# A change to a kernel

A Trainium2 kernel in raw Bass. Each change is traced through the code before it is run; then its result is given, and at the end why.

## The inputs

From the reference program:

~~~python
kernel_name = 'mk_pixart_resid_d2_seqx_r4_528a12'
~~~

The reference program's inputs, by name, type and shape:

~~~text
x: float32 [4, 512, 256]
ctx_1024: float32 [4, 64, 256]
condB_tau: float32 [4]
fside_BxS2_0: float32 [4, 64]
L0_xcond_Wq: float32 [256, 256]
L0_xcond_bq: float32 [256]
L0_xcond_Wk: float32 [256, 256]
L0_xcond_bk: float32 [256]
L0_xcond_Wv: float32 [256, 256]
L0_xcond_bv: float32 [256]
L0_xcond_Wo: float32 [256, 256]
L0_xcond_bo: float32 [256]
L0_ffn_W_r: float32 [256, 256]
L0_ffn_W_k: float32 [256, 256]
L0_ffn_W_v: float32 [256, 256]
L0_ffn_mu_r: float32 [256]
L0_ffn_mu_k: float32 [256]
L1_xcond_Wq: float32 [256, 256]
L1_xcond_bq: float32 [256]
L1_xcond_Wk: float32 [256, 256]
L1_xcond_bk: float32 [256]
L1_xcond_Wv: float32 [256, 256]
L1_xcond_bv: float32 [256]
L1_xcond_Wo: float32 [256, 256]
L1_xcond_bo: float32 [256]
L1_ffn_W1: float32 [8, 256, 1024]
L1_ffn_b1: float32 [8, 1024]
L1_ffn_W2: float32 [8, 1024, 256]
L1_ffn_b2: float32 [8, 256]
L1_ffn_Wr: float32 [256, 8]
L1_ffn_br: float32 [8]
~~~

## The kernel

This version passes the check below. Parts that the changes do not touch are left out, as marked.

~~~python
from contextlib import ExitStack
import concourse.bass as bass
from concourse import mybir
F32, BF16 = mybir.dt.float32, mybir.dt.bfloat16
I32, U32 = mybir.dt.int32, mybir.dt.uint32
ALU = mybir.AluOpType
ACT = mybir.ActivationFunctionType
AX_X = mybir.AxisListType.X
P = 128
B, L, S, D = 4, 512, 64, 256
H, E = 16, 16
C = D // P
JT = L // P
NT = B * JT
G = H // C
PAIRS = H // 2
VW = 2 * (E + 1)
X, FF = 8, 1024
# ... lines 19 to 21 left out
SLOTS = (2 * B * L - X) // P + X
SPARE = SLOTS - 2 * B * L // P
ROWS = X * REGION + SPARE * P
RW = D + 4
W1ST, W2ND, FIRST, TOKEN = range(D, RW)
PAIR = 2
TILES = PAIR * JT
HALVES = JT // 2
ATT = PAIR * JT
# ... lines 31 to 42 left out
BQ, BK, MU_R, MU_K = (0, 4), (2, 6), 8, 10
COLS = 12
def order_of_stages():
    out = []
    def turns(k, g):
        return [("turn", k, g, h) for h in range(HALVES)]
    def norms(k, g):
        return [("norm", k, g, j) for j in range(JT)]
    def attention(l, start, between):
        first, last = l * ATT, (l + 1) * ATT - 1
# ... lines 53 to 58 stand in the diff
                out.extend([("scores", n + 1), ("shift", n + 1), ("exp", n + 1)])
            else:
                out.extend(between.get(-1, []))
# ... lines 62 to 69 stand in the diff
    out.extend(norms(0, 0) + turns(0, 0) + [("queries", 0, 0), ("keys", 0, 0), ("keys", 0, 1)] + norms(0, 1))
# ... lines 71 to 78 stand in the diff
        if j:
# ... lines 80 to 89 stand in the diff
ADDED = {s: n for n, s in enumerate(x for x in ORDER if x[0] in ("project", "value"))}
class Signal:
    def __init__(self, sem, per):
        self.sem, self.per = sem, per
    def value(self, i, k):
        return i * self.per + k
def build(nc, x_in, ctx_in, tau_in, mats_in, cols_in, vecs_in, w1_in, w2_in, wr_in, out):
    routed = nc.dram_tensor("routed_rows", (ROWS, RW), F32, kind="Internal").ap()
    stack = ExitStack()
    with stack:
# ... lines 100 to 103 left out
        def sem(name):
            return stack.enter_context(nc.semaphore(name))
        def signal(name, per):
            return Signal(sem(name), per)
# ... lines 108 to 123 left out
        vbd = lent(2 * B * PAIRS, VW)
        keys = lent(2 * C, B * S)
# ... lines 126 to 130 left out
        xnT = lent(PAIR, C, L + 1)
# ... lines 132 to 135 left out
        xn = sb("xn", [P, TILES, RW])
# ... lines 137 to 147 left out
        cols = sb("cols", [P, COLS])
        omu = sb("omu", [P, 4])
        wr = sb("wr", [P, C, X])
        tau = sb("tau", [P, B])
# ... lines 152 to 161 left out
        r8 = sb("r8", [P, PAIR, 11, JT, X])
        r1 = sb("r1", [P, PAIR, 10, JT])
        ranks = sb("ranks", [P, PAIR, 2, JT, X])
        chosen = sb("chosen", [P, TILES, X], BF16)
# ... lines 166 to 168 left out
        token = sb("token", [P, NT])
        count = sb("count", [P, X])
        where_ = sb("where", [P, 2, TILES], U32)
# ... lines 172 to 175 left out
        xg = xn[:, 0, :]
# ... lines 177 to 181 left out
        slot_cols = sb("slot_cols", [P, SLOTS, RW - D])
        slot_w = sb("slot_w", [P, SLOTS, 3])
        slot_tok = sb("slot_tok", [P, 1], U32)
        iota_s = sb("iota_s", [P, SLOTS])
        ge = probs[:, 0:SLOTS * X].rearrange("p (s e) -> p s e", e=X)
        gen = probs[:, SLOTS * X:2 * SLOTS * X].rearrange("p (s e) -> p s e", e=X)
        tt = sb("tt", [P, 4, X])
        tti = sb("tti", [P, X], I32)
        st = sb("st", [P, 5, SLOTS])
        slot_row = sb("slot_row", [1, SLOTS], I32)
        slot_exp = sb("slot_exp", [1, SLOTS], I32)
        ps_t = [pb("ps_t0", 512), pb("ps_t1", 512)]
        ps_s = pb("ps_s", 1024)
        ps_p = pb("ps_p", 1024)
# ... lines 196 to 201 stand in the diff
        const_ready = sem("const_ready")
        const_step = sem("const_step")
        split_ready = sem("split_ready")
        pre_step = sem("pre_step")
        pre_mm = sem("pre_mm")
        pre_ev = sem("pre_ev")
        DVE_STEPS = 152
        dve_step = signal("dve_step", DVE_STEPS)
        pool_step = signal("pool_step", 24)
        mv_ready = signal("mv_ready", 24)
        rstd_ready = signal("rstd_ready", 24)
        xn_ready = signal("xn_ready", 32)
        turned = signal("turned", len(TURN))
        turn_read = signal("turn_read", len(TURN))
        q_done = signal("q_done", 2 * PAIR * C)
        q_out = signal("q_out", 2 * PAIR * C)
        kbd_ready = signal("kbd_ready", 2 * PAIR * C)
        s_done = signal("s_done", 2 * ATT * C)
        sub_done = signal("sub_done", 2 * ATT * C)
        exp_done = signal("exp_done", 2 * ATT * C)
        pt_done = signal("pt_done", 2 * ATT * C)
        pt_out = signal("pt_out", 2 * ATT * C)
        pv_done = signal("pv_done", 2 * ATT)
        on_done = signal("on_done", 2 * ATT)
# ... lines 226 to 232 stand in the diff
        rg_done = signal("rg_done", PAIR * 2)
        gate_done = signal("gate_done", PAIR * 2)
        val_done = signal("val_done", PAIR * JT)
        lsub_done = signal("lsub_done", PAIR)
        lexp_done = signal("lexp_done", PAIR)
        gap_done = signal("gap_done", PAIR)
        gexp_done = signal("gexp_done", PAIR)
        chosen_done = signal("chosen_done", PAIR)
        packed_done = signal("packed_done", PAIR)
        rows_free = [sem(f"rows_free{g}") for g in range(PAIR)]
        scattered = [signal(f"scattered{g}", 16 * 2 * JT) for g in range(PAIR)]
        passed = sem("passed")
# ... lines 245 to 262 left out
        def mixed(w, g, c):
            return (qT, kbd)[w][:, g, c, :]
        def kact(g, c):
            return xnT[:, g, c, 1:L + 1]
        def gate_of(g, half):
            return qT[:, g, half, :]
        def stage_of(own):
# ... lines 270 to 275 stand in the diff
                          w1_in[e].rearrange("(c p) f -> p c f", p=P)).then_inc(done, 16)
            eng.dma_start(experts[:, at + C * FF:at + EW].rearrange("p (k d) -> p k d", k=KF),
                          w2_in[e].rearrange("(k p) d -> p k d", p=P)).then_inc(done, 16)
        block = stack.enter_context(nc.Block())
        @block.sync
        def _(sp):
            sp.dma_start(ctxT, ctx_in.rearrange("(c p) (b s) -> p c b s", p=P, b=B)).then_inc(ld_ctx, 16)
            src = mats_in.rearrange("m (c p) n -> p (m c) n", p=P)
            x_tiles = x_in.rearrange("(t p) d -> p t d", p=P)
            sp.dma_start(x[:, 0:TILES, :], x_tiles[:, 0:TILES, :]).then_inc(ld_x[0], 16)
            sp.dma_start(mats[:, 0:FIRST_MATS * C, :], src[:, 0:FIRST_MATS * C, :]).then_inc(ld_mats, 16)
            sp.dma_start(mats[:, FIRST_MATS * C:, :], src[:, FIRST_MATS * C:, :]).then_inc(ld_more, 16)
            sp.dma_start(x[:, TILES:NT, :], x_tiles[:, TILES:NT, :]).then_inc(ld_x[1], 16)
            sp.wait_ge(split_ready, 3)
            for i in range(3):
                sp.dma_start(rows3[i:i + 1, :].rearrange("o (p k) -> o p k", k=VECW), vpart[:, i, :]).then_inc(ld_rows3, 16)
            sp.wait_ge(const_ready, 1)
            sp.dma_start(routed.rearrange("(n p) k -> p n k", p=P),
                         empty[:, :].unsqueeze(1).to_broadcast([P, ROWS // P, RW])).then_inc(ld_fill, 16)
            for e in range(EARLY):
                load_expert(sp, e, ld_early)
            def write_out(i):
                sp.wait_ge(x_done.sem, x_done.value(i, x_done.per))
                sp.dma_start(out[0:B * L, :].rearrange("(t p) d -> p t d", p=P)[:, bass.ds(i * TILES, TILES), :],
                             x[:, bass.ds(i * TILES, TILES), :]).then_inc(xout, 16)
            with sp.Fori(0, B // PAIR - 1) as i:
                write_out(i)
                for g in range(PAIR):
                    sp.wait_ge(scattered[g].sem, scattered[g].value(i, scattered[g].per))
                    sp.sem_inc(rows_free[g], 1)
# ... lines 306 to 324 stand in the diff
            pool.memset(fill, 0.0).then_inc(const_step, 1)
            pool.wait_ge(const_step, 1)
            pool.iota(fill[:, TOKEN:TOKEN + 1], [[0, 1]], base=B * L, channel_multiplier=1,
                      allow_small_or_imprecise_dtypes=True).then_inc(const_ready, 1)
# ... lines 329 to 334 left out
            pool.memset(xnT[:, :, :, 0:1], 0.0).then_inc(const_ready, 1)
# ... lines 336 to 340 left out
            pool.affine_select(out=mask[:, :], in_=mask[:, :], compare_op=ALU.is_ge, fill=0.0, base=0,
                               pattern=[[-E, G]], channel_multiplier=1).then_inc(const_step, 1)
            pool.wait_ge(const_step, 6)
            pool.affine_select(out=mask[:, :], in_=mask[:, :], compare_op=ALU.is_ge, fill=0.0, base=E - 1,
                               pattern=[[E, G]], channel_multiplier=-1).then_inc(const_step, 1)
# ... lines 346 to 348 left out
            pool.iota(iota_s[:, :], [[1, SLOTS]], base=0, channel_multiplier=0, allow_small_or_imprecise_dtypes=True).then_inc(const_ready, 1)
            pool.iota(token[:, :], [[P, NT]], base=0, channel_multiplier=1, allow_small_or_imprecise_dtypes=True).then_inc(const_ready, 1)
            pool.wait_ge(const_step, 7)
            for free in rows_free:
                pool.sem_inc(free, 1)
            for i in range(B // PAIR):
                at = slice(i * TILES, (i + 1) * TILES)
                pool.wait_ge(mv0_ready, (i + 1) * TILES)
                pool.tensor_scalar(rstd0[:, at], mv0[:, at, 1], EPS, None, ALU.add).then_inc(const_step, 1)
                pool.wait_ge(const_step, 8 + i)
                pool.tensor_tensor(rstd0[:, at], rstd0[:, at], halfneg[:, :].to_broadcast([P, TILES]), ALU.pow).then_inc(rstd0_ready, 1)
            pool.wait_ge(pre_ev, PRE_KEYS)
            with pool.Fori(0, B // PAIR) as i:
                def norm(k, g, j):
                    if k == 0:
                        return
                    t = g * JT + j
                    n = (k - 1) * TILES + t + 1
                    pool.wait_ge(mv_ready.sem, mv_ready.value(i, n))
                    pool.sem_inc(passed, 1)
                    pool.tensor_scalar(veps[:, t:t + 1], mv[:, t, 1:2], EPS, None, ALU.add).then_inc(pool_step.sem, 1)
                    pool.wait_ge(pool_step.sem, pool_step.value(i, n))
                    pool.tensor_tensor(rstd[:, t:t + 1], veps[:, t:t + 1], halfneg[:, :], ALU.pow).then_inc(rstd_ready.sem, 1)
                def block_diagonal_keys(l, g):
                    if l == 1:
                        pool.wait_ge(rg_done.sem, rg_done.value(i, 2 * (g + 1)))
                    for c in range(C):
                        pool.tensor_tensor(
                            kbd[:, g, c, :].rearrange("p (h s) -> p h s", h=G),
                            keys[:, l * C + c, bass.ds((i * PAIR + g) * S, S)].unsqueeze(1).to_broadcast([P, G, S]),
                            mask[:, :].unsqueeze(2).to_broadcast([P, G, S]), ALU.mult).then_inc(kbd_ready.sem, 1)
                def scatter(g, j):
                    if j == 0:
                        pool.wait_ge(packed_done.sem, packed_done.value(i, g + 1))
                        pool.sem_inc(passed, 1)
                        pool.wait_ge(ld_fill, 16)
                    t = g * JT + j
                    for k in range(2):
# ... lines 387 to 393 stand in the diff
                pool.sem_inc(passed, 1)
                pool.indirect_dma_start(out=out, out_offset=bass.IndirectOffsetOnAxis(ap=slot_tok[:, 0:1], axis=0),
                                        in_=ysb[:, :], in_offset=None, compute_op=ALU.add).then_inc(added, 16)
                pool.wait_ge(added, 16 * s + 16)
                pool.sem_inc(ysb_free, 1)
        @block.scalar
        def _(act):
# ... lines 401 to 411 stand in the diff
                    act.activation(to, ps_t[n % 2][:, 0:width], ACT.Copy).then_inc(turn_read.sem, 1)
                def turn(k, g, h):
                    copy_turned(TURN["turn", k, g, h], xnT[:, g, :, 1 + 2 * h * P:1 + 2 * (h + 1) * P], 2 * D)
                def turn_out(n):
                    copy_turned(TURN["turn_out", n], oT[:, n % 2, :, :], D)
                def queries(l, g):
                    for c in range(C):
                        n = (PAIR * l + g) * C + c + 1
                        act.wait_ge(q_done.sem, q_done.value(i, n))
                        act.activation(qT[:, g, c, :], (ps_w, ps_o)[c][:, :], ACT.Identity,
                                       bias=cols[:, BQ[l] + c:BQ[l] + c + 1]).then_inc(q_out.sem, 1)
                def exp(n):
                    for c in range(C):
# ... lines 425 to 427 left out
                        act.activation(probs[:, c * 512:(c + 1) * 512], shifted[:, c * 512:(c + 1) * 512],
                                       ACT.Exp).then_inc(exp_done.sem, 1)
# ... lines 430 to 436 left out
                def before(g):
                    act.wait_ge(turn_read.sem, turn_read.value(i, TURN["turn", 1, g, HALVES - 1] + 1))
                    for w in range(2):
                        for c in range(C):
                            act.activation(mixed(w, g, c), xnT[:, g, c, 0:L], ACT.Copy,
                                           scale=omu[:, 2 * (1 - w) + c:2 * (1 - w) + c + 1]).then_inc(prev_done.sem, 1)
                def key(g):
# ... lines 444 to 450 stand in the diff
                        act.wait_ge(rg_done.sem, rg_done.value(i, g * 2 + half + 1))
                        act.activation(gate_of(g, half), ps_p[:, half * 512:(half + 1) * 512], ACT.Tanh,
# ... lines 453 to 463 stand in the diff
                          "before": before, "key": key, "gate": gate, "logits": logits, "choose": choose,
                          "ranks": ranked})
            def xgT_out(n_done):
                act.wait_ge(xt_done, n_done)
# ... lines 468 to 476 left out
            with act.Fori(0, SLOTS - 2) as s:
# ... lines 478 to 482 left out
            act.wait_ge(ht_done, SLOTS - 1)
            gelu(SLOTS - 1, 0)
            gelu(SLOTS - 1, 1)
        @block.tensor
        def _(pe):
# ... lines 488 to 503 left out
            for l in range(2):
                for b in range(B):
                    bank = (ps_w, ps_o)[m % 2]
                    pe.wait_ge(pre_ev, PRE_KEYS - B + B * m if m < 2 else PRE_KEYS + 2 * (m - 1))
                    for k in range(C):
                        pe.matmul(bank[:, 0:D], ctxT[:, k, b, :], mat(WV[l], k), start=(k == 0), stop=False)
                    pe.matmul(bank[:, 0:D], ones3, rows3[:, BV[l]:BV[l] + D], start=False, stop=True).then_inc(pre_mm, 1)
# ... lines 511 to 516 stand in the diff
                    if bank in frees:
                        signal_, n = frees[bank]
                        pe.wait_ge(signal_.sem, signal_.value(i, n))
                def turn_bank(n):
                    if n >= 2:
                        pe.wait_ge(turn_read.sem, turn_read.value(i, n - 1))
# ... lines 523 to 530 left out
                def turn(k, g, h):
                    pe.wait_ge(xn_ready.sem, xn_ready.value(i, k * TILES + g * JT + 2 * h + 2))
                    transposed(TURN["turn", k, g, h], [xn[:, g * JT + 2 * h + m, 0:D] for m in range(2)])
                def queries(l, g):
                    pe.wait_ge(turn_read.sem, turn_read.value(i, TURN["turn", 2 * l, g, HALVES - 1] + 1))
                    for c in range(C):
                        n = (PAIR * l + g) * C + c + 1
                        wait_free("wo"[c])
                        for k in range(C):
                            mm = pe.matmul((ps_w, ps_o)[c][:, :], mat(WQ[l], k)[:, c * P:(c + 1) * P],
                                           xnT[:, g, k, 1:L + 1], start=(k == 0), stop=(k == C - 1))
                        mm.then_inc(q_done.sem, 1)
                        frees["wo"[c]] = (q_out, n)
                def scores(n):
                    l, g, j = n // ATT, n % ATT // JT, n % JT
# ... lines 546 to 558 left out
                def turn_probs(n):
                    if n == ATT:
# ... lines 561 to 568 left out
                def values(n):
                    l, g = n // ATT, n % ATT // JT
                    wait_free("o")
                    for a in range(PAIRS):
                        if a % (PAIRS // C) == 0:
                            pe.wait_ge(pt_out.sem, pt_out.value(i, n * C + a // (PAIRS // C) + 1))
                        mm = pe.matmul(ps_o[:, a * VW:(a + 1) * VW], probsT[:, a, :],
                                       vbd[:, bass.ds((i * PAIR + g) * PAIRS + (l * B * PAIRS + a), 1), :].rearrange("p a w -> p (a w)"),
# ... lines 577 to 579 left out
                def turn_out(n):
                    pe.wait_ge(on_done.sem, on_done.value(i, n + 1))
                    transposed(TURN["turn_out", n], [onorm])
                def project(n):
                    l = n // ATT
                    pe.wait_ge(turn_read.sem, turn_read.value(i, TURN["turn_out", n] + 1))
                    wait_free("w")
                    for k in range(C):
                        pe.matmul(ps_w[:, 0:D], oT[:, n % 2, k, :], mat(WO[l], k), start=(k == 0), stop=False)
# ... lines 589 to 595 stand in the diff
                        pe.wait_ge(relu_done.sem, relu_done.value(i, g * C))
                    for c in range(C):
                        for k in range(C):
                            mm = pe.matmul(ps_s[:, c * L:(c + 1) * L], mat(FK, k)[:, c * P:(c + 1) * P], mixed(0, g, k),
# ... lines 600 to 606 stand in the diff
                        pe.wait_ge(gate_done.sem, gate_done.value(i, g * 2))
                    for j in range(JT):
                        for k in range(C):
                            mm = pe.matmul(ps_p[:, j * D:(j + 1) * D], mixed(1, g, k)[:, j * P:(j + 1) * P], mat(FR, k),
                                           start=(k == 0), stop=(k == C - 1))
                        if j % 2:
                            mm.then_inc(rg_done.sem, 1)
                def value(g, j):
                    if j == 0:
                        pe.wait_ge(kact_done.sem, kact_done.value(i, (g + 1) * C))
                    wait_free("wo"[j % 2])
                    for k in range(C):
                        mm = pe.matmul((ps_w, ps_o)[j % 2][:, 0:D], kact(g, k)[:, j * P:(j + 1) * P], mat(FV, k),
                                       start=(k == 0), stop=(k == C - 1))
                    mm.then_inc(val_done.sem, 1)
                    frees["wo"[j % 2]] = (x_done, ADDED["value", g, j] + 1)
                def logits(g):
                    n = TURN["logits", g]
                    bank = turn_bank(n)
                    pe.wait_ge(turn_read.sem, turn_read.value(i, TURN["turn", 3, g, HALVES - 1] + 1))
                    for t in range(JT):
                        to = bank[:, t * X:(t + 1) * X]
                        for k in range(C):
                            pe.matmul(to, xnT[:, g, k, 1 + t * P:1 + (t + 1) * P], wr[:, k, :], start=(k == 0), stop=False)
                        mm = pe.matmul(to, ones3, rows3[:, BR:BR + X], start=False, stop=True)
                    mm.then_inc(turned.sem, 1)
                def ranked(g):
                    bank = turn_bank(TURN["ranks", g])
                    pe.wait_ge(chosen_done.sem, chosen_done.value(i, g + 1))
                    picks = chosen[:, g * JT:(g + 1) * JT, :].rearrange("p t e -> p (t e)")
                    pe.matmul(bank[:, 0:JT * X], tri[:, :], picks, start=True, stop=True)
                    pe.matmul(bank[:, JT * X:2 * JT * X], ones[:, :], picks, start=True, stop=True).then_inc(turned.sem, 1)
# ... lines 639 to 669 left out
            first = expert_of(0)
# ... lines 671 to 686 left out
            with pe.Fori(0, EARLY - 1) as s:
                steady(s)
            pe.wait_ge(ld_late, 32 * (X - 1 - EARLY))
            with pe.Fori(EARLY - 1, X - 2) as s:
                steady(s)
            pe.wait_ge(ld_last, 32)
            with pe.Fori(X - 2, SLOTS - 2) as s:
                steady(s)
            nxt = expert_of(SLOTS - 1)
            pe.wait_ge(gelu_done, 2 * SLOTS - 3)
            pe.wait_ge(xt_out, SLOTS)
            hidden(nxt, 0)
            pe.wait_ge(gelu_done, 2 * SLOTS - 2)
            hidden_transposed()
            hidden(nxt, 1)
            own = expert_of(SLOTS - 2)
            pe.wait_ge(ht_out, 2 * SLOTS - 2)
            pe.wait_ge(ps_y_free, SLOTS - 1)
            result(own)
            pe.wait_ge(gelu_done, 2 * SLOTS)
            hidden_transposed()
            own = expert_of(SLOTS - 1)
            pe.wait_ge(ht_out, 2 * SLOTS)
            pe.wait_ge(ps_y_free, SLOTS)
# ... lines 711 to 725 stand in the diff
            dve.tensor_copy(vpart[:, 1, :], vres[:, 0, :]).then_inc(split_ready, 1)
# ... lines 727 to 733 stand in the diff
                done[0] += TILES
# ... lines 735 to 744 stand in the diff
                    dve.wait_ge(pre_mm, n + 1)
                    for b in range(B):
                        dve.tensor_scalar(keys[:, l * C + c, b * S:(b + 1) * S], (ps_w, ps_o)[n % 2][:, b * S:(b + 1) * S],
                                          cols[:, BK[l] + c:BK[l] + c + 1], tau[:, b:b + 1], ALU.add, ALU.mult).then_inc(pre_ev, 1)
                    n += 1
            for l in range(2):
                for b in range(B):
                    dve.wait_ge(pre_mm, n + 1)
                    for q in range(2):
                        half = slice(q * S, (q + 1) * S)
                        at = (l * B + b) * PAIRS
                        to = vbd[half, at:at + PAIRS, q * (E + 1):q * (E + 1) + E]
# ... lines 757 to 762 stand in the diff
            dve.wait_ge(const_ready, 11)
            dve.wait_ge(rstd0_ready, B // PAIR)
            links = [0]
            def mark(ins):
                links[0] += 1
                ins.then_inc(dve_step.sem, 1)
                return links[0]
            def link(b, ins):
                n = mark(ins)
                dve.wait_ge(dve_step.sem, dve_step.value(b, n))
            with dve.Fori(0, B // PAIR) as i:
                links[0] = 0
                def tile_of(t):
                    return x[:, bass.ds(i * TILES + t, 1), :].rearrange("p t d -> p (t d)")
                def statistics(t):
                    dve.sem_inc(passed, 1)
                    link(i, dve.bn_stats(fstat[:, t, :], tile_of(t)))
                    dve.sem_inc(passed, 1)
                    dve.bn_aggr(mv[:, t, :], fstat[:, t, :]).then_inc(mv_ready.sem, 1)
                def norm(k, g, j):
                    t = g * JT + j
                    if k == 0:
                        dve.wait_ge(rows_free[g], i + 1)
                        mean, scale = mv0[:, bass.ds(i * TILES + t, 1), 0], rstd0[:, bass.ds(i * TILES + t, 1)]
                    else:
                        n = (k - 1) * TILES + t + 1
# ... lines 789 to 791 left out
                    dve.tensor_scalar(xn[:, t, 0:D], tile_of(t), mean, scale, ALU.subtract, ALU.mult).then_inc(xn_ready.sem, 1)
                def shift(n):
                    for c in range(C):
# ... lines 795 to 797 left out
                        link(i, dve.tensor_reduce(top, scores, AX_X, ALU.max))
                        if n:
                            dve.wait_ge(exp_done.sem, exp_done.value(i, (n - 1) * C + c + 1))
                        dve.tensor_tensor(shifted[:, c * 512:(c + 1) * 512].rearrange("p (h s) -> p h s", h=G), scores,
                                          top.unsqueeze(2).to_broadcast([P, G, S]), ALU.subtract).then_inc(sub_done.sem, 1)
                def values(n):
                    dve.wait_ge(pv_done.sem, pv_done.value(i, n + 1))
                    sums = ps_o[:, 0:PAIRS * VW].rearrange("p (h w) -> p h w", h=H)
                    link(i, dve.reciprocal(rsum[:, :], sums[:, :, E]))
                    dve.tensor_tensor(onorm[:, :].rearrange("p (h e) -> p h e", h=H), sums[:, :, 0:E],
                                      rsum[:, :].unsqueeze(2).to_broadcast([P, H, E]), ALU.mult).then_inc(on_done.sem, 1)
                def project(n):
                    t = n % ATT
                    dve.wait_ge(pr_done.sem, pr_done.value(i, n + 1))
                    dve.tensor_tensor(tile_of(t), tile_of(t), ps_w[:, 0:D], ALU.add).then_inc(x_done.sem, 1)
# ... lines 813 to 824 stand in the diff
                        dve.tensor_tensor(kact(g, c), kact(g, c), kact(g, c), ALU.mult).then_inc(kact_done.sem, 1)
                def value(g, j):
                    t = g * JT + j
                    dve.wait_ge(val_done.sem, val_done.value(i, t + 1))
                    dve.wait_ge(gate_done.sem, gate_done.value(i, g * 2 + j // 2 + 1))
                    link(i, dve.scalar_tensor_tensor(out=gated, in0=gate_of(g, j // 2)[:, j % 2 * D:(j % 2 + 1) * D], scalar=1.0,
                                                     in1=(ps_w, ps_o)[j % 2][:, 0:D], op0=ALU.add, op1=ALU.mult))
                    dve.scalar_tensor_tensor(out=tile_of(t), in0=gated, scalar=0.5, in1=tile_of(t),
                                             op0=ALU.mult, op1=ALU.add).then_inc(x_done.sem, 1)
                    dve.wait_ge(x_done.sem, x_done.value(i, ADDED["value", g, j] + 1))
                    statistics(t)
                def spread(a):
                    return a.unsqueeze(2).to_broadcast([P, JT, X])
                def along(a):
                    return a.unsqueeze(1).to_broadcast([P, JT, X])
                def pick(g, p, top, first, hot, t1, t2):
                    link(i, dve.tensor_reduce(r1[:, g, top], r8[:, g, p], AX_X, ALU.max))
                    link(i, dve.tensor_tensor(r8[:, g, t1], r8[:, g, p], spread(r1[:, g, top]), ALU.is_equal))
                    link(i, dve.scalar_tensor_tensor(out=r8[:, g, t2], in0=r8[:, g, t1], scalar=float(-X),
# ... lines 844 to 871 stand in the diff
                        mark(dve.tensor_tensor(r8[:, g, 8, t], ranks[:, g, 0, t], count[:, :], ALU.add))
                        link(i, dve.tensor_tensor(count[:, :], ranks[:, g, 1, t], count[:, :], ALU.add))
                    link(i, dve.tensor_tensor(r8[:, g, 9], r8[:, g, 8], along(region[:, :]), ALU.add))
                    for k in range(2):
                        link(i, dve.tensor_tensor(r8[:, g, 4 + k], r8[:, g, 9], r8[:, g, 3 + 4 * k], ALU.mult))
                        link(i, dve.tensor_reduce(r1[:, g, 3 + k], r8[:, g, 4 + k], AX_X, ALU.add))
                        link(i, dve.tensor_copy(where_[:, k, g * JT:(g + 1) * JT], r1[:, g, 3 + k]))
                    dve.sem_inc(packed_done.sem, 1)
                stage_of({"norm": norm, "shift": shift, "values": values, "project": project,
                          "mix": mix, "key": key, "value": value, "choose": choose, "places": places})
                assert links[0] == DVE_STEPS, links[0]
            done[0] = 0
            def tstep(ins):
                done[0] += 1
                ins.then_inc(tab_step, 1)
                dve.wait_ge(tab_step, done[0])
            def over_slots(a):
                return a.unsqueeze(1).to_broadcast([P, SLOTS, X])
            tstep(dve.tensor_scalar(tt[:, 0, :], count[:, :], float(P - 1), None, ALU.add))
# ... lines 891 to 895 left out
            tstep(dve.tensor_tensor_scan(tt[:, 3, :], tt[:, 2, :], tt[:, 1, :], 0.0, ALU.mult, ALU.add))
            tstep(dve.tensor_tensor(ge, iota_s[:, :].unsqueeze(2).to_broadcast([P, SLOTS, X]),
                                    over_slots(tt[:, 3, :]), ALU.is_ge))
            tstep(dve.tensor_reduce(st[:, 0, :], ge, AX_X, ALU.add))
# ... lines 900 to 905 left out
            dve.tensor_scalar(slot_row[:, :], st[0:1, 3, :], float(P), None, ALU.mult).then_inc(tables, 1)
            dve.tensor_copy(slot_exp[:, :], st[0:1, 4, :]).then_inc(tables, 1)
            dve.sem_inc(ps_y_free, 1)
            dve.sem_inc(ysb_free, 1)
# ... lines 910 to 922 left out
            def weigh(s):
                dve.wait_ge(wi_out, s + 1)
                expert = st[:, 4, bass.ds(s, 1)]
                for k, (col, test) in enumerate([(0, ALU.is_equal), (1, ALU.not_equal)]):
                    dve.tensor_scalar(column(slot_w, s, k), column(slot_cols, s, FIRST - D), expert,
                                      column(slot_cols, s, col), test, ALU.mult).then_inc(tab_step, 1)
                dve.wait_ge(tab_step, SLOT_STEPS * s + (TABS + 2))
                dve.tensor_tensor(column(slot_w, s, 2), column(slot_w, s, 0), column(slot_w, s, 1), ALU.add).then_inc(tab_step, 1)
                dve.wait_ge(ysb_free, s + 1)
                dve.tensor_copy(slot_tok[:, :], column(slot_cols, s, TOKEN - D)).then_inc(tab_step, 1)
                dve.wait_ge(tab_step, SLOT_STEPS * s + (TABS + 4))
                dve.wait_ge(y_done, s + 1)
                dve.tensor_scalar(ysb[:, :], ps_w[:, 0:D], column(slot_w, s, 2), None, ALU.mult).then_inc(ps_y_free, 1)
                dve.wait_ge(ps_y_free, s + 2)
                dve.sem_inc(tok_out, 1)
# ... lines 938 to 946 left out
def kernel(**inputs):
# ... lines 948 to 958 left out
    cols = np.ascontiguousarray(np.concatenate([get(n).reshape(C, P) for n in by_col]).T)
# ... lines 960 to 967 left out
    args = [nc.dram_tensor(n, a.shape, mybir.dt.from_np(a.dtype), kind="ExternalInput").ap() for n, a in arrays.items()]
    args.append(nc.dram_tensor("out_x", (B * L + P, D), F32, kind="ExternalOutput").ap())
# ... lines 970 to 972 left out
~~~

## The check

Each version is built for the chip and then run in the instruction-level simulator with its race detector on. The run must end, and the outputs must be finite and agree with the reference within bounds. A version can fail by a data race, a semaphore race, a deadlock, NaN or inf, wrong values, a read of memory that it has not written, or a refusal by the build. The simulator fills memory that was never written with NaN and refuses most reads of bytes that still belong to an earlier tile. The race detector takes semaphore waits and drains, with what follows from them, as order. Queue order serves between TensorE's matmuls and transposes, except in the row-tile case below; on another engine it does not order a compute instruction's write after an earlier compute instruction's read, whatever the distance. It also counts as data races, when nothing orders them, two engines on one PSUM bank and 32-partition quadrant, reads included; two matmuls from different row tiles of one tiling mode into one bank and quadrant; and two Pool instructions in which different Q7 cores both read or both write the same 16 partitions, the cores being counted from each operand's start partition. A wait on an engine's compute instruction covers its earlier compute instructions. Most reads of SBUF or PSUM bytes last written under another tensor's name are refused, padding included.

## Change 1, to the kernel above

~~~diff
--- before.py
+++ after.py
@@ -53,6 +53,8 @@
         out.extend([("scores", first), ("shift", first), ("exp", first)] + start)
         for n in range(first, last + 1):
             out.append(("turn_probs", n))
+            if n > first + 1:
+                out.append(("norm", 2 * l + 1, (n - 2 - first) // JT, (n - 2 - first) % JT))
             if n > first:
                 out.append(("turn_out", n - 1))
             if n < last:
@@ -62,8 +64,6 @@
             out.append(("values", n))
             if n > first:
                 out.append(("project", n - 1))
-            if n > first + 1:
-                out.append(("norm", 2 * l + 1, (n - 2 - first) // JT, (n - 2 - first) % JT))
             out.extend(between.get(n - first, []))
         out.extend([("turn_out", last)] + between.get(ATT, []) + [("project", last)])
         out.extend(("norm", 2 * l + 1, PAIR - 1, j) for j in (JT - 2, JT - 1))
@@ -71,8 +71,8 @@
     attention(0, turns(0, 1) + [("queries", 0, 1)],
               {JT: [("turn", 1, 0, 0)], JT + 1: [("turn", 1, 0, 1), ("before", 0)], JT + 2: [("mix", 0)],
                -1: [("key", 0)], ATT: [("gate", 0)]})
-    out.extend([("value", 0, 0), ("value", 0, 1)] + turns(1, 1) + [("before", 1), ("value", 0, 2), ("value", 0, 3), ("mix", 1)])
-    out.extend(norms(2, 0) + turns(2, 0) + [("key", 1), ("keys", 1, 0), ("queries", 1, 0), ("gate", 1)])
+    out.extend([("value", 0, 0), ("value", 0, 1)] + turns(1, 1) + [("before", 1), ("mix", 1), ("value", 0, 2), ("value", 0, 3)])
+    out.extend([("key", 1)] + norms(2, 0) + turns(2, 0) + [("keys", 1, 0), ("gate", 1), ("queries", 1, 0)])
     fill = []
     for j in range(JT):
         fill.append(("value", 1, j))
@@ -80,10 +80,11 @@
             fill.append(("norm", 2, 1, j - 1))
     fill.append(("norm", 2, 1, JT - 1))
     attention(1, fill, {0: [("keys", 1, 1), ("turn", 2, 1, 0)], 1: [("turn", 2, 1, 1), ("queries", 1, 1)],
-                        JT: [("turn", 3, 0, 0)], JT + 1: [("turn", 3, 0, 1), ("logits", 0)], JT + 2: [("choose", 0)],
-                        -1: [("ranks", 0)], ATT: [("places", 0)]})
-    out.extend(turns(3, 1) + [("logits", 1)] + [("scatter", 0, j) for j in range(JT)])
-    out.extend([("choose", 1), ("ranks", 1), ("places", 1)] + [("scatter", 1, j) for j in range(JT)])
+                        JT: [("turn", 3, 0, 0)], JT + 1: [("turn", 3, 0, 1), ("logits", 0), ("choose", 0, 0)],
+                        JT + 2: [("choose", 0, 1)], JT + 3: [("choose", 0, 2)], ATT: [("ranks", 0), ("choose", 0, 3)]})
+    out.extend(turns(3, 1) + [("places", 0), ("logits", 1)] + [("scatter", 0, j) for j in range(JT)])
+    out.extend([("choose", 1, part) for part in range(3)] + [("ranks", 1), ("choose", 1, 3), ("places", 1)])
+    out.extend(("scatter", 1, j) for j in range(JT))
     return out
 ORDER = order_of_stages()
 TURN = {s: n for n, s in enumerate(x for x in ORDER if x[0] in ("turn", "turn_out", "logits", "ranks"))}
@@ -196,6 +197,7 @@
         ps_o = pb("ps_o", 512)
         ps_w = pb("ps_w", 512)
         ld_ctx, ld_mats, ld_more, ld_small, ld_vecs = (sem(n) for n in ("ld_ctx", "ld_mats", "ld_more", "ld_small", "ld_vecs"))
+        ld_wr = sem("ld_wr")
         ld_x = [sem(f"ld_x{i}") for i in range(B // PAIR)]
         ld_rows3, ld_fill, ld_early, ld_late, ld_last = (sem(n) for n in ("ld_rows3", "ld_fill", "ld_early", "ld_late", "ld_last"))
         mv0_ready, rstd0_ready = sem("mv0_ready"), sem("rstd0_ready")
@@ -226,7 +228,8 @@
         pr_done = signal("pr_done", 2 * ATT)
         x_done = signal("x_done", len(ADDED))
         prev_done = signal("prev_done", PAIR * 2 * C)
-        mix_done = signal("mix_done", PAIR * 2 * C)
+        mixk_done = signal("mixk_done", PAIR * C)
+        mixr_done = signal("mixr_done", PAIR * C)
         key_done = signal("key_done", PAIR * C)
         relu_done = signal("relu_done", PAIR * C)
         kact_done = signal("kact_done", PAIR * C)
@@ -270,6 +273,13 @@
             for stage, *which in ORDER:
                 if stage in own:
                     own[stage](*which)
+        def mix_with(eng, i, g, w, done):
+            for c in range(C):
+                eng.wait_ge(prev_done.sem, prev_done.value(i, (g * 2 + w) * C + c + 1))
+                eng.sem_inc(passed, 1)
+                mu = (MU_K, MU_R)[w] + c
+                eng.scalar_tensor_tensor(out=mixed(w, g, c), in0=xnT[:, g, c, 1:L + 1], scalar=cols[:, mu:mu + 1],
+                                         in1=mixed(w, g, c), op0=ALU.mult, op1=ALU.add).then_inc(done.sem, 1)
         def load_expert(eng, e, done):
             at = e * EW
             eng.dma_start(experts[:, at:at + C * FF].rearrange("p (c f) -> p c f", c=C),
@@ -306,19 +316,21 @@
             write_out(B // PAIR - 1)
             for e in range(EARLY, X - 1):
                 load_expert(sp, e, ld_late)
-            sp.wait_ge(packed_done.sem, B // PAIR * packed_done.per)
-            load_expert(sp, X - 1, ld_last)
             sp.wait_ge(tables, 2)
             for done_ in scattered:
                 sp.wait_ge(done_.sem, B // PAIR * done_.per)
             def load_slot(s):
                 row = sp.value_load(slot_row[0:1, bass.ds(s, 1)], min_val=0, max_val=ROWS - P)
                 sp.dma_start(xg, routed[bass.ds(row, P), :]).then_inc(xg_loaded, 16)
-            load_slot(0)
-            with sp.Fori(1, SLOTS) as s:
+            def load_next_slot(s):
                 sp.wait_ge(xt_done, s)
                 sp.wait_ge(wi_out, s)
                 load_slot(s)
+            load_slot(0)
+            load_next_slot(1)
+            load_expert(sp, X - 1, ld_last)
+            with sp.Fori(2, SLOTS) as s:
+                load_next_slot(s)
         @block.gpsimd
         def _(pool):
             fill = empty[:, :]
@@ -387,7 +399,9 @@
                         pool.indirect_dma_start(
                             out=routed, out_offset=bass.IndirectOffsetOnAxis(ap=where_[:, k, t:t + 1], axis=0),
                             in_=xn[:, t, :], in_offset=None).then_inc(scattered[g].sem, 16)
-                stage_of({"norm": norm, "keys": block_diagonal_keys, "scatter": scatter})
+                def mix(g):
+                    mix_with(pool, i, g, 1, mixr_done)
+                stage_of({"norm": norm, "keys": block_diagonal_keys, "mix": mix, "scatter": scatter})
             pool.wait_ge(xout, 16 * (B // PAIR + 1))
             with pool.Fori(0, SLOTS) as s:
                 pool.wait_ge(tok_out, s + 1)
@@ -401,11 +415,11 @@
             act.dma_start(vecs[:, :], vecs_in.rearrange("(p k) -> p k", k=VECW)).then_inc(ld_vecs, 16)
             act.dma_start(cols[:, :], cols_in).then_inc(ld_small, 16)
             act.dma_start(tau[:, :], tau_in.rearrange("(o b) -> o b", o=1).partition_broadcast(P).rearrange("p o b -> p (o b)")).then_inc(ld_small, 16)
-            act.dma_start(wr[:, :, :], wr_in.rearrange("(c p) e -> p c e", p=P)).then_inc(ld_small, 16)
+            act.dma_start(wr[:, :, :], wr_in.rearrange("(c p) e -> p c e", p=P)).then_inc(ld_wr, 16)
             act.wait_ge(const_ready, 1)
             act.dma_start(out[B * L:B * L + P, :], empty[:, 0:D]).then_inc(xout, 16)
-            act.wait_ge(ld_small, 48)
-            act.wait_ge(pre_step, 1)
+            act.wait_ge(ld_small, 32)
+            act.wait_ge(pre_step, 2 + 2 + TILES + 1)
             with act.Fori(0, B // PAIR) as i:
                 def copy_turned(n, to, width):
                     act.wait_ge(turned.sem, turned.value(i, n + 1))
@@ -444,7 +458,8 @@
                     for c in range(C):
                         act.wait_ge(key_done.sem, key_done.value(i, g * C + c + 1))
                         if c == 0:
-                            act.wait_ge(mix_done.sem, mix_done.value(i, (g + 1) * 2 * C))
+                            act.wait_ge(mixk_done.sem, mixk_done.value(i, (g + 1) * C))
+                            act.wait_ge(mixr_done.sem, mixr_done.value(i, (g + 1) * C))
                         act.activation(kact(g, c), ps_s[:, c * L:(c + 1) * L], ACT.Relu).then_inc(relu_done.sem, 1)
                 def gate(g):
                     for half in range(2):
@@ -453,11 +468,13 @@
                                        scale=0.5).then_inc(gate_done.sem, 1)
                 def logits(g):
                     copy_turned(TURN["logits", g], r8[:, g, 10].rearrange("p t e -> p (t e)"), JT * X)
-                def choose(g):
-                    act.wait_ge(lsub_done.sem, lsub_done.value(i, g + 1))
-                    act.activation(r8[:, g, 1], r8[:, g, 0], ACT.Exp).then_inc(lexp_done.sem, 1)
-                    act.wait_ge(gap_done.sem, gap_done.value(i, g + 1))
-                    act.activation(r1[:, g, 7], r1[:, g, 6], ACT.Exp).then_inc(gexp_done.sem, 1)
+                def choose(g, part):
+                    if part == 0:
+                        act.wait_ge(lsub_done.sem, lsub_done.value(i, g + 1))
+                        act.activation(r8[:, g, 1], r8[:, g, 0], ACT.Exp).then_inc(lexp_done.sem, 1)
+                    elif part == 2:
+                        act.wait_ge(gap_done.sem, gap_done.value(i, g + 1))
+                        act.activation(r1[:, g, 7], r1[:, g, 6], ACT.Exp).then_inc(gexp_done.sem, 1)
                 def ranked(g):
                     copy_turned(TURN["ranks", g], ranks[:, g].rearrange("p a t e -> p (a t e)"), 2 * JT * X)
                 stage_of({"turn": turn, "turn_out": turn_out, "queries": queries, "exp": exp, "turn_probs": turn_probs,
@@ -511,6 +528,7 @@
                     m += 1
             pe.wait_ge(pre_ev, PRE_KEYS + PRE_VALS)
             pe.wait_ge(ld_more, 16)
+            pe.wait_ge(ld_wr, 16)
             with pe.Fori(0, B // PAIR) as i:
                 frees = {}
                 def wait_free(bank):
@@ -589,7 +607,7 @@
                     pe.matmul(ps_w[:, 0:D], ones3, rows3[:, BO[l]:BO[l] + D], start=False, stop=True).then_inc(pr_done.sem, 1)
                     frees["w"] = (x_done, ADDED["project", n] + 1)
                 def key(g):
-                    pe.wait_ge(mix_done.sem, mix_done.value(i, g * 2 * C + C))
+                    pe.wait_ge(mixk_done.sem, mixk_done.value(i, (g + 1) * C))
                     if g == 0:
                         pe.wait_ge(sub_done.sem, sub_done.value(i, ATT * C))
                     else:
@@ -600,7 +618,7 @@
                                            start=(k == 0), stop=(k == C - 1))
                         mm.then_inc(key_done.sem, 1)
                 def gate(g):
-                    pe.wait_ge(mix_done.sem, mix_done.value(i, (g + 1) * 2 * C))
+                    pe.wait_ge(mixr_done.sem, mixr_done.value(i, (g + 1) * C))
                     if g == 0:
                         pe.wait_ge(pt_out.sem, pt_out.value(i, ATT * C))
                     else:
@@ -711,15 +729,15 @@
             result(own)
         @block.vector
         def _(dve):
-            dve.wait_ge(ld_vecs, 16)
             done = [0]
             def step(ins):
                 done[0] += 1
                 ins.then_inc(pre_step, 1)
                 dve.wait_ge(pre_step, done[0])
-            dve.wait_ge(ld_small, 48)
-            step(dve.tensor_scalar(omu[:, :], cols[:, MU_R:MU_R + 4], -1.0, 1.0, ALU.mult, ALU.add))
-            step(dve.tensor_scalar(tau[:, :], tau[:, :], 1.0 / E ** 0.5, None, ALU.mult))
+            dve.memset(vbd[:, :, :], 0.0).then_inc(pre_step, 1)
+            dve.memset(count[:, :], 0.0).then_inc(pre_step, 1)
+            done[0] += 2
+            dve.wait_ge(ld_vecs, 16)
             dve.tensor_copy(vpart[:, 0, :], vecs[:, :]).then_inc(split_ready, 1)
             dve.wait_ge(split_ready, 1)
             step(dve.tensor_tensor(vres[:, 0, :], vecs[:, :], vpart[:, 0, :], ALU.subtract))
@@ -727,7 +745,7 @@
             dve.wait_ge(split_ready, 2)
             step(dve.tensor_tensor(vres[:, 1, :], vres[:, 0, :], vpart[:, 1, :], ALU.subtract))
             dve.tensor_copy(vpart[:, 2, :], vres[:, 1, :]).then_inc(split_ready, 1)
-            for i in range(B // PAIR):
+            def statistics_of(i):
                 dve.wait_ge(ld_x[i], 16)
                 for t in range(i * TILES, (i + 1) * TILES):
                     dve.bn_stats(fstat0[:, t, :], x[:, t, :]).then_inc(pre_step, 1)
@@ -735,10 +753,10 @@
                 dve.wait_ge(pre_step, done[0])
                 for t in range(i * TILES, (i + 1) * TILES):
                     dve.bn_aggr(mv0[:, t, :], fstat0[:, t, :]).then_inc(mv0_ready, 1)
-            dve.memset(vbd[:, :, :], 0.0).then_inc(pre_step, 1)
-            dve.memset(count[:, :], 0.0).then_inc(pre_step, 1)
-            done[0] += 2
-            dve.wait_ge(pre_step, done[0])
+            statistics_of(0)
+            dve.wait_ge(ld_small, 32)
+            step(dve.tensor_scalar(omu[:, :], cols[:, MU_R:MU_R + 4], -1.0, 1.0, ALU.mult, ALU.add))
+            step(dve.tensor_scalar(tau[:, :], tau[:, :], 1.0 / E ** 0.5, None, ALU.mult))
             n = 0
             for l in range(2):
                 for c in range(C):
@@ -757,6 +775,8 @@
                         frm = (ps_w, ps_o)[n % 2][half, 0:D].rearrange("s (a q d) -> s a q d", q=2, d=E)[:, :, q, :]
                         dve.tensor_copy(to, frm).then_inc(pre_ev, 1)
                     n += 1
+            for i in range(1, B // PAIR):
+                statistics_of(i)
             for q in range(2):
                 col = q * (E + 1) + E
                 step(dve.memset(vbd[q * S:(q + 1) * S, :, col:col + 1], 1.0))
@@ -813,12 +833,7 @@
                     dve.wait_ge(x_done.sem, x_done.value(i, ADDED["project", n] + 1))
                     statistics(t)
                 def mix(g):
-                    for w in range(2):
-                        for c in range(C):
-                            dve.wait_ge(prev_done.sem, prev_done.value(i, (g * 2 + w) * C + c + 1))
-                            mu = (MU_K, MU_R)[w] + c
-                            dve.scalar_tensor_tensor(out=mixed(w, g, c), in0=xnT[:, g, c, 1:L + 1], scalar=cols[:, mu:mu + 1],
-                                                     in1=mixed(w, g, c), op0=ALU.mult, op1=ALU.add).then_inc(mix_done.sem, 1)
+                    mix_with(dve, i, g, 0, mixk_done)
                 def key(g):
                     for c in range(C):
                         dve.wait_ge(relu_done.sem, relu_done.value(i, g * C + c + 1))
@@ -844,28 +859,32 @@
                                                      in1=along(iota8[:, :]), op0=ALU.mult, op1=ALU.add))
                     link(i, dve.tensor_reduce(r1[:, g, first], r8[:, g, t2], AX_X, ALU.min))
                     link(i, dve.tensor_tensor(r8[:, g, hot], along(iota8m[:, :]), spread(r1[:, g, first]), ALU.is_equal))
-                def choose(g):
+                def choose(g, part):
                     mine = slice(g * JT, (g + 1) * JT)
-                    dve.wait_ge(turn_read.sem, turn_read.value(i, TURN["logits", g] + 1))
-                    link(i, dve.tensor_reduce(r1[:, g, 0], r8[:, g, 10], AX_X, ALU.max))
-                    dve.tensor_tensor(r8[:, g, 0], r8[:, g, 10], spread(r1[:, g, 0]), ALU.subtract).then_inc(lsub_done.sem, 1)
-                    dve.wait_ge(lexp_done.sem, lexp_done.value(i, g + 1))
-                    link(i, dve.tensor_reduce(r1[:, g, 1], r8[:, g, 1], AX_X, ALU.add))
-                    link(i, dve.reciprocal(r1[:, g, 2], r1[:, g, 1]))
-                    link(i, dve.tensor_tensor(r8[:, g, 2], r8[:, g, 1], spread(r1[:, g, 2]), ALU.mult))
-                    pick(g, 2, 3, 4, 3, 4, 5)
-                    link(i, dve.scalar_tensor_tensor(out=r8[:, g, 6], in0=r8[:, g, 3], scalar=-2.0, in1=r8[:, g, 2],
-                                                     op0=ALU.mult, op1=ALU.add))
-                    pick(g, 6, 5, 8, 7, 4, 5)
-                    dve.tensor_tensor(chosen[:, mine, :], r8[:, g, 3], r8[:, g, 7], ALU.add).then_inc(chosen_done.sem, 1)
-                    dve.tensor_tensor(r1[:, g, 6], r1[:, g, 5], r1[:, g, 3], ALU.subtract).then_inc(gap_done.sem, 1)
-                    dve.wait_ge(gexp_done.sem, gexp_done.value(i, g + 1))
-                    link(i, dve.tensor_scalar(r1[:, g, 8], r1[:, g, 7], 1.0, None, ALU.add))
-                    link(i, dve.reciprocal(r1[:, g, 9], r1[:, g, 8]))
-                    mark(dve.tensor_copy(xn[:, mine, W1ST], r1[:, g, 9]))
-                    mark(dve.tensor_tensor(xn[:, mine, W2ND], r1[:, g, 9], r1[:, g, 7], ALU.mult))
-                    mark(dve.tensor_scalar(xn[:, mine, FIRST], r1[:, g, 4], float(X), None, ALU.add))
-                    mark(dve.tensor_copy(xn[:, mine, TOKEN], token[:, bass.ds(i * TILES + g * JT, JT)]))
+                    if part == 0:
+                        dve.wait_ge(turn_read.sem, turn_read.value(i, TURN["logits", g] + 1))
+                        link(i, dve.tensor_reduce(r1[:, g, 0], r8[:, g, 10], AX_X, ALU.max))
+                        dve.tensor_tensor(r8[:, g, 0], r8[:, g, 10], spread(r1[:, g, 0]), ALU.subtract).then_inc(lsub_done.sem, 1)
+                    elif part == 1:
+                        dve.wait_ge(lexp_done.sem, lexp_done.value(i, g + 1))
+                        link(i, dve.tensor_reduce(r1[:, g, 1], r8[:, g, 1], AX_X, ALU.add))
+                        link(i, dve.reciprocal(r1[:, g, 2], r1[:, g, 1]))
+                        link(i, dve.tensor_tensor(r8[:, g, 2], r8[:, g, 1], spread(r1[:, g, 2]), ALU.mult))
+                        pick(g, 2, 3, 4, 3, 4, 5)
+                        link(i, dve.scalar_tensor_tensor(out=r8[:, g, 6], in0=r8[:, g, 3], scalar=-2.0, in1=r8[:, g, 2],
+                                                         op0=ALU.mult, op1=ALU.add))
+                    elif part == 2:
+                        pick(g, 6, 5, 8, 7, 4, 5)
+                        dve.tensor_tensor(chosen[:, mine, :], r8[:, g, 3], r8[:, g, 7], ALU.add).then_inc(chosen_done.sem, 1)
+                        dve.tensor_tensor(r1[:, g, 6], r1[:, g, 5], r1[:, g, 3], ALU.subtract).then_inc(gap_done.sem, 1)
+                    else:
+                        mark(dve.tensor_scalar(xn[:, mine, FIRST], r1[:, g, 4], float(X), None, ALU.add))
+                        mark(dve.tensor_copy(xn[:, mine, TOKEN], token[:, bass.ds(i * TILES + g * JT, JT)]))
+                        dve.wait_ge(gexp_done.sem, gexp_done.value(i, g + 1))
+                        link(i, dve.tensor_scalar(r1[:, g, 8], r1[:, g, 7], 1.0, None, ALU.add))
+                        link(i, dve.reciprocal(r1[:, g, 9], r1[:, g, 8]))
+                        mark(dve.tensor_copy(xn[:, mine, W1ST], r1[:, g, 9]))
+                        mark(dve.tensor_tensor(xn[:, mine, W2ND], r1[:, g, 9], r1[:, g, 7], ALU.mult))
                 def places(g):
                     dve.wait_ge(turn_read.sem, turn_read.value(i, TURN["ranks", g] + 1))
                     for t in range(JT):
~~~

### Trace

1. Hunks in order.
 - ORDER: `norm(2l+1, n-2)` moves ahead of `turn_out(n-1)`. `mix(1)` goes before `value(0,2)`, and `key(1)` before `norms(2,0)`. `gate(1)` precedes `queries(1,0)`. `choose` splits into parts 0..3, `ranks(0)` moves to slot ATT, and `places(0)` follows `turns(3,1)`.
 - Semaphores: `ld_wr` is new; `mix_done` becomes `mixk_done` and `mixr_done`, PAIR*C each.
 - `mix_with` is a shared helper; w=1 (kbd) runs on Pool, w=0 (qT) on DVE.
 - SP: the `packed_done` wait goes; expert X-1 loads after slots 0 and 1.
 - ACT: `ld_small` 32, `pre_step` 2+2+TILES+1, `key` waits for both mixes, `choose` by parts.
 - PE: waits `ld_wr`; `key` waits `mixk_done`, `gate` waits `mixr_done`.
 - DVE: memsets first, then the splits, `statistics_of(0)`, omu and tau; `statistics_of(1)` comes after the value evacuation.
 - DVE `choose` writes FIRST and TOKEN before waiting for `gexp_done`.

2. Setup counts. Memsets make `pre_step` 2, the two `vres` steps make 4, eight `bn_stats` make 12, omu makes 13, tau 14. ACT waits 2+2+8+1 = 13, exactly omu. ACT reads omu in `before` only; cols (biases) are covered by `ld_small` 32 from two DMAs of 16. Is the vbd memset ordered before the copies into vbd without its old wait? The first `step` waits for 3, a DVE instruction after both memsets, so the wait covers them. DVE reads cols after `ld_small` 32, and keys read tau after its step wait of 14.

3. wr: its DMA posts `ld_wr` 16. The printed reader is `logits` on PE, inside the loop after `pe.wait_ge(ld_wr, 16)`. Closed.

4. Does moving `statistics_of(1)` starve someone? Pool waits `mv0_ready` 16 before its loop. DVE reaches it after `pre_mm` work, which needs PE, and PE's printed waits need `pre_ev` from DVE only. Pool's `const_ready` increments precede its `mv0_ready` waits, so DVE's wait for 11 is met. DVE reads mv0 and rstd0 after `rstd0_ready` 2. Where fstat0, mv0 and vecs are placed is left out; the printed lines show no overlap.

5. Pool mix operands. `mixed(1,g,c)` is kbd, the other input is xnT, the scalar is a [P,1] column of cols: all SBUF, so the Trainium skill's ban on Pool with PSUM is not touched. Partitions start at 0, so each Q7 core keeps its own 16. Pool never waits for `ld_small`; ACT did before any `prev_done`, so the wait on `prev_done` carries it. For i=0, g=0 Pool waits 3 and 4; g=1 waits 7 and 8; i=1, g=0 waits 11 and 12. ACT increments w=0 first, c=0,1, then w=1, matching `(g*2+w)*C+c+1`. DVE waits 1,2 and 5,6.

6. Consumers of the mixes. PE `key(g)` reads qT and waits `mixk_done` (g+1)*2: 2, then 4. PE `gate(g)` reads kbd and waits `mixr_done` 2, then 4. ACT Relu overwrites `kact(g,c)`, which both mixes read; at c == 0 it waits for both. These also transitively cover ACT's own earlier reads in `before`. Pool's later write of kbd in `keys(1,g)` waits `rg_done` 2(g+1), after PE's gate, after the mix. For i=1 `keys(0,g)` follows scatter, which waited `packed_done`, downstream of all l=1 scores.

7. Deadlock around the reordered middle. Pool: norm(1,1,3), mix(1), norms(2,0). Mix(1) needs ACT `before(1)`, which needs turns(1,1), which needs Pool's earlier norms. DVE: value(0,0), value(0,1), mix(1), value(0,2), value(0,3), key(1), norms(2,0). PE: values 0,1, turns(1,1), values 2,3, key(1), turns(2,0), gate(1), queries(1,0). ACT: turns, before(1), key(1), turns(2,0), gate(1), queries(1,0). No edge points forward. `gate(1)` writes qT[:,1] after ACT waited key_done of both c, so PE is done with it. `queries(1,0)` writes qT[:,0]; its chain runs through turns(2,0) and norm(2,0,3), after DVE value(0,3) read the gate. ps_s for key(1) waits relu_done 2; ps_p for gate(1) waits gate_done 2.

8. Moved norm: at n = first+2, norm of tile 0 needs statistics(0) in project(first), placed in iteration first+1. At n = last, tile 5 needs project(5), in iteration 6. Pool counts stay in tile order, t = 0..7 per k. `turn(1,0,1)` at JT+1 needs tiles 2,3; tile 3 is normed in that same iteration, earlier. The waits inside `norm` at 789-791 are left out; turn(k-1) of those tiles precedes in any case.

9. Choose. The four parts hold the same links and marks as before (4 marks among them), and mix never had links, so `DVE_STEPS` 152 still holds. Are r1/r8 values alive across parts? Second `pick` writes r1[5], r1[8], r8[4,5,7]; FIRST reads r1[4], hot sets r8[3] and r8[7] survive to `places`. `places` overwrites r1[3], r1[4] after links whose waits cover the FIRST mark. ACT part 0 waits lsub from DVE part 0; part 2 waits gap from DVE part 2 at n = last, after values(15) and project(14), whose ACT inputs precede it. DVE part 3 then waits gexp: met.

10. `ranks(0)`: PE waits `chosen_done` from part 2 at n=last. TURN is rebuilt from ORDER, so PE and ACT agree on bank parity and counts; project(last) comes after on all engines. `places(0)` waits turn_read of ranks. xn's extra columns are disjoint from PE's 0:D reads, and `rows_free` guards the previous scatter.

11. SP tail. Does `load_next_slot(1)` wait on something needing expert X-1? It needs `xt_done` 1 and `wi_out` 1, slot 0's transpose and table work; PE waits `ld_last` only before its third loop, from slot X-2. Range(2, SLOTS) plus 0 and 1 gives every slot once. Is the lent memory free without `packed_done`? `tables` 2 follows DVE's final places, and `scattered` DMAs were issued after `packed_done`, so both imply it.

12. Weighing. Every printed new wait has a matching producer and no cycle appears. The riskiest new access is Pool's in-place mix of kbd reading xnT, closed against ACT's Relu by `act.wait_ge(mixr_done.sem, mixr_done.value(i, (g + 1) * C))`. Remaining doubt sits in left-out aliases of the setup buffers and builder acceptance of the Pool operation. The forecast is a pass.

Verdict before the run: it passes the check (chance of passing: 80 in 100).

### Result

The version was refused by the build.

~~~text
ValueError: I-275: Engine Pool is invalid for TensorScalarPtr instruction. Must be DVE. A scalar_tensor_tensor runs only on the Vector engine (DVE), and the compiler refuses the program. Use nc.vector.scalar_tensor_tensor
  line 404, in _: stage_of({"norm": norm, "keys": block_diagonal_keys, "mix": mix, "scatter": scatter})
  line 275, in stage_of: own[stage](*which)
  line 403, in mix: mix_with(pool, i, g, 1, mixr_done)
  line 281, in mix_with: eng.scalar_tensor_tensor(out=mixed(w, g, c), in0=xnT[:, g, c, 1:L + 1], scalar=cols[:, mu:mu + 1],
~~~

## Trying a fix

The build refuses an instruction: the error on I-275 says that `scalar_tensor_tensor` runs only on the Vector engine. The traceback leads from Pool's `stage_of` through the new `mix` to `mix_with(pool, i, g, 1, mixr_done)` and `eng.scalar_tensor_tensor`. The helper passes `eng` as either engine, and change 1 gave it Pool for w=1. A repair can keep that mix on Pool with forms Pool already uses. One `tensor_tensor` cannot both scale and add, and a product would need scratch. With m = MU_R's column and omu = 1 - m, m*x + omu*prev equals (prev - x)*omu + x, which three in-place operations on kbd compute, if ACT leaves prev unscaled for w=1. The two dependent steps need completion waits. No other printed Pool line uses the refused form.

~~~diff
--- before.py
+++ after.py
@@ -231,4 +231,5 @@
         mixk_done = signal("mixk_done", PAIR * C)
         mixr_done = signal("mixr_done", PAIR * C)
+        mixr_step = signal("mixr_step", PAIR * C * 2)
         key_done = signal("key_done", PAIR * C)
         relu_done = signal("relu_done", PAIR * C)
@@ -401,5 +402,15 @@
                             in_=xn[:, t, :], in_offset=None).then_inc(scattered[g].sem, 16)
                 def mix(g):
-                    mix_with(pool, i, g, 1, mixr_done)
+                    for c in range(C):
+                        now = xnT[:, g, c, 1:L + 1]
+                        to = mixed(1, g, c)
+                        n = (g * C + c) * 2
+                        pool.wait_ge(prev_done.sem, prev_done.value(i, (g * 2 + 1) * C + c + 1))
+                        pool.sem_inc(passed, 1)
+                        pool.tensor_tensor(to, to, now, ALU.subtract).then_inc(mixr_step.sem, 1)
+                        pool.wait_ge(mixr_step.sem, mixr_step.value(i, n + 1))
+                        pool.tensor_tensor(to, to, omu[:, c:c + 1].to_broadcast([P, L]), ALU.mult).then_inc(mixr_step.sem, 1)
+                        pool.wait_ge(mixr_step.sem, mixr_step.value(i, n + 2))
+                        pool.tensor_tensor(to, to, now, ALU.add).then_inc(mixr_done.sem, 1)
                 stage_of({"norm": norm, "keys": block_diagonal_keys, "mix": mix, "scatter": scatter})
             pool.wait_ge(xout, 16 * (B // PAIR + 1))
@@ -454,5 +465,5 @@
                         for c in range(C):
                             act.activation(mixed(w, g, c), xnT[:, g, c, 0:L], ACT.Copy,
-                                           scale=omu[:, 2 * (1 - w) + c:2 * (1 - w) + c + 1]).then_inc(prev_done.sem, 1)
+                                           scale=1.0 if w else omu[:, 2 * (1 - w) + c:2 * (1 - w) + c + 1]).then_inc(prev_done.sem, 1)
                 def key(g):
                     for c in range(C):
~~~

Pool now issues only `tensor_tensor`. Each `mixr_step` wait meets an increment just issued: eight per iteration, matching PAIR * C * 2. Pool's read of omu is ordered by ACT's `pre_step` wait of 13 and then `prev_done`. `mixr_done` keeps its four counts, so Relu and `gate` stay guarded. No new memory is taken. Risks are rounding of the rearranged sum, one more semaphore, and a fault elsewhere in the large change that the refused build hid; a pass is likelier. Chance of passing: 77 in 100.

The patched version passed the check.

The pass confirms that the build accepts three `tensor_tensor` operations on Pool and that the rearranged sum stays within bounds; the patched version was not run on a chip. The forecast's "Pool now issues only `tensor_tensor`" is true of `mix` but not of all of Pool: `norm` still issues `tensor_scalar`. The patch cures the fault and keeps the mix on Pool, at three instructions in place of one and two more waits for each `c`. No hunk was tested alone.

## Why change 1 failed

An instruction has to be one that the issuing engine supports, whatever its operands are. The rule that decides the case comes from the build's message: a `scalar_tensor_tensor` runs only on the Vector engine. Before the change both mixes were issued by `dve.scalar_tensor_tensor`, so these lines met it.

On a chip. The build refuses this version, so no program exists and nothing reaches a chip.

The trace in hindsight. Step 5 went wrong. It checked that all operands are in SBUF, that partitions start at 0 and that the `prev_done` values match. It never asked whether `scalar_tensor_tensor` exists on Pool. Step 12 named "builder acceptance of the Pool operation" as a remaining doubt, yet left it untested and forecast a pass.

The printed code gave a hint, though not the rule. In the printed lines of the kernel before the change, Pool computes with `tensor_scalar` and `tensor_tensor`, while every `scalar_tensor_tensor` belongs to `dve`. The change was thus the first printed use of that instruction on Pool.

The wait values that step 5 worked out for `prev_done` hold, and the patched version still uses them. Step 9 holds too. Before and after, `choose` has one link, then three, one `scalar_tensor_tensor` link, two `pick` calls of five links each, two links and four marks, so its total of 21 is unchanged.

To carry over. When a change moves an instruction to another engine, check that the engine supports that instruction as well as its operands' memory, partitions and waits. A `scalar_tensor_tensor` moved from DVE to Pool is refused by the build.
